# The closing section that combines the two DRAM accumulation totals into the on-chip result rows, with the semaphores around it

A Trainium2 kernel in raw Bass, reviewed for correctness before it was run.

## The reference

~~~python
import numpy as np
import jax
import jax.numpy as jnp
def _softmax(x, axis=-1):
    return jax.nn.softmax(x, axis=axis)
def _gelu(x):
    return jax.nn.gelu(x, approximate=True)
def _silu(x):
    return jax.nn.silu(x)
def _sigmoid(x):
    return jax.nn.sigmoid(x)
def _layernorm(x, axis=-1, eps=1e-05):
    m = jnp.mean(x, axis=axis, keepdims=True)
    v = jnp.var(x, axis=axis, keepdims=True)
    return (x - m) / jnp.sqrt(v + eps)
def _scatter_add(tgt, idx, src, axis=0):
    return tgt.at[idx].add(src)
def _segment_sum(src, seg, n):
    return jax.ops.segment_sum(src, seg, n)
kernel_name = 'mk_decoder_postln_d1_seqx_r4_87b41d'
def setup_inputs(seed: int=0):
    np.random.seed(seed)
    _w = jnp.asarray
    def _rec_inputs():
        import jax
        import jax.numpy as jnp
        _rk = jax.random.key(seed)
        x = 7.22e-05 + 1 * jax.random.normal(jax.random.fold_in(_rk, 1), (32, 128, 256), jnp.float32)
        _lenS = 128 - jax.random.randint(jax.random.fold_in(_rk, 7), (32,), 0, max(1, 128 // 4) + 1, jnp.int32)
        _lenS2 = 128 - jax.random.randint(jax.random.fold_in(_rk, 8), (32,), 0, max(1, 128 // 4) + 1, jnp.int32)
        _ctx_1024P = jax.random.normal(jax.random.fold_in(_rk, 11), (32, 16, 256), jnp.float32)
        _ctx_1024c = jax.random.dirichlet(jax.random.fold_in(_rk, 511), 0.3 * jnp.ones((16,), jnp.float32), (32, 128))
        _ctx_1024t = jnp.einsum('bsk,bkd->bsd', _ctx_1024c, _ctx_1024P)
        _ctx_1024t = _ctx_1024t * jax.lax.rsqrt(jnp.mean(jnp.square(_ctx_1024t)) + 1e-12) * 0.953939
        ctx_1024 = 4.13588e-05 + 0.999923 * (_ctx_1024t + 0.3 * jax.random.normal(jax.random.fold_in(_rk, 611), (32, 128, 256), jnp.float32))
        return (x, ctx_1024)
    x, ctx_1024 = _rec_inputs()
    def _L0_attn_setup():
        import jax, jax.numpy as jnp
        import numpy as np
        NUM_HEADS = 16
        USE_MASKING = True
        NEG_INF = -1000000000.0
        key = jax.random.key(seed)
        k1, k2 = jax.random.split(key)
        B, S, D = (2, 512, 256)
        x = jax.random.normal(k1, (B, S, D), dtype=jnp.float32)
        qkv_weights = jax.random.normal(k2, (D, 3 * D), dtype=jnp.float32) * (1.0 / np.sqrt(D))
        return {'x': x, 'qkv_weights': qkv_weights}
    _L0_attn_all = _L0_attn_setup()
    _L0_attn_in = {k: v for k, v in _L0_attn_all.items() if k in ('qkv_weights',)}
    del _L0_attn_all
    def _L0_xattn_setup():
        import jax, jax.numpy as jnp
        import numpy as np
        EMBED_DIM = 256
        HEAD_DIM = 256
        GAMMA = 0.96875
        THETA = 10000.0
        SCALE_BASE = 512.0
        def _dup_interleave(x):
            return jnp.repeat(x, 2, axis=-1)
        def _rotate_half(x):
            x_even = x[..., ::2]
            x_odd = x[..., 1::2]
            return jnp.stack((-x_odd, x_even), axis=-1).reshape(x.shape)
        def _xpos(x, offset=0, inverse_scale=False):
            l = x.shape[-2]
            half = HEAD_DIM // 2
            scale_vec = (jnp.arange(0, HEAD_DIM, 2, dtype=jnp.float32) + 0.4 * HEAD_DIM) / (1.4 * HEAD_DIM)
            pos = jnp.arange(offset, offset + l, dtype=jnp.float32)
            scale = scale_vec[None, :] ** (pos / SCALE_BASE)[:, None]
            freqs = 1.0 / THETA ** (jnp.arange(half, dtype=jnp.float32) / half)
            sin_in = pos[:, None] * freqs[None, :]
            sin, cos = (jnp.sin(sin_in), jnp.cos(sin_in))
            if inverse_scale:
                scale = 1.0 / scale
            return x * _dup_interleave(cos * scale) + _rotate_half(x) * _dup_interleave(sin * scale)
        def _decay_mask(l, gamma):
            idx = jnp.arange(l, dtype=jnp.float32)
            diff = idx[:, None] - idx[None, :]
            return jnp.where(diff >= 0, gamma ** diff, 0.0)
        key = jax.random.key(seed)
        k1, k2, k3, k4, k5, k6 = jax.random.split(key, 6)
        B, L = (4, 512)
        s = 1.0 / np.sqrt(EMBED_DIM)
        return {'q': jax.random.normal(k1, (B, L, EMBED_DIM), dtype=jnp.float32), 'k': jax.random.normal(k2, (B, L, EMBED_DIM), dtype=jnp.float32), 'v': jax.random.normal(k3, (B, L, EMBED_DIM), dtype=jnp.float32), 'Wq': jax.random.normal(k4, (EMBED_DIM, HEAD_DIM), dtype=jnp.float32) * s, 'Wk': jax.random.normal(k5, (EMBED_DIM, HEAD_DIM), dtype=jnp.float32) * s, 'Wv': jax.random.normal(k6, (EMBED_DIM, HEAD_DIM), dtype=jnp.float32) * s}
    _L0_xattn_all = _L0_xattn_setup()
    _L0_xattn_in = {k: v for k, v in _L0_xattn_all.items() if k in ('Wq', 'Wk', 'Wv')}
    del _L0_xattn_all
    def _L0_ffn_setup():
        import jax, jax.numpy as jnp
        import numpy as np
        D_MODEL = 256
        FFN = 256
        N_EXPERTS = 8
        N_SHARED = 1
        TOP_K = 2
        B, S = (2, 512)
        def _swiglu(h):
            a, b = jnp.split(h, 2, axis=-1)
            return jax.nn.silu(a) * b
        key = jax.random.key(seed)
        ks = jax.random.split(key, 12)
        sc = 0.02
        return {'x': jax.random.normal(ks[0], (B, S, D_MODEL), dtype=jnp.float32), 'gate_w': jax.random.normal(ks[1], (D_MODEL, N_EXPERTS), dtype=jnp.float32) * sc, 'gate_b': jnp.zeros((N_EXPERTS,), dtype=jnp.float32), 'sw1': jax.random.normal(ks[2], (N_SHARED, D_MODEL, 2 * FFN), dtype=jnp.float32) * sc, 'sb1': jnp.zeros((N_SHARED, 2 * FFN), dtype=jnp.float32), 'sw2': jax.random.normal(ks[3], (N_SHARED, FFN, D_MODEL), dtype=jnp.float32) * sc, 'sb2': jnp.zeros((N_SHARED, D_MODEL), dtype=jnp.float32), 'rw1': jax.random.normal(ks[4], (N_EXPERTS, D_MODEL, 2 * FFN), dtype=jnp.float32) * sc, 'rb1': jnp.zeros((N_EXPERTS, 2 * FFN), dtype=jnp.float32), 'rw2': jax.random.normal(ks[5], (N_EXPERTS, FFN, D_MODEL), dtype=jnp.float32) * sc, 'rb2': jnp.zeros((N_EXPERTS, D_MODEL), dtype=jnp.float32)}
    _L0_ffn_all = _L0_ffn_setup()
    _L0_ffn_in = {k: v for k, v in _L0_ffn_all.items() if k in ('gate_w', 'gate_b', 'sw1', 'sb1', 'sw2', 'sb2', 'rw1', 'rb1', 'rw2', 'rb2')}
    del _L0_ffn_all
    return {'x': x, 'ctx_1024': ctx_1024, 'L0_attn_qkv_weights': _L0_attn_in['qkv_weights'], 'L0_xattn_Wq': _L0_xattn_in['Wq'], 'L0_xattn_Wk': _L0_xattn_in['Wk'], 'L0_xattn_Wv': _L0_xattn_in['Wv'], 'L0_ffn_gate_w': _L0_ffn_in['gate_w'], 'L0_ffn_gate_b': _L0_ffn_in['gate_b'], 'L0_ffn_sw1': _L0_ffn_in['sw1'], 'L0_ffn_sb1': _L0_ffn_in['sb1'], 'L0_ffn_sw2': _L0_ffn_in['sw2'], 'L0_ffn_sb2': _L0_ffn_in['sb2'], 'L0_ffn_rw1': _L0_ffn_in['rw1'], 'L0_ffn_rb1': _L0_ffn_in['rb1'], 'L0_ffn_rw2': _L0_ffn_in['rw2'], 'L0_ffn_rb2': _L0_ffn_in['rb2']}
def reference(x, ctx_1024, L0_attn_qkv_weights, L0_xattn_Wq, L0_xattn_Wk, L0_xattn_Wv, L0_ffn_gate_w, L0_ffn_gate_b, L0_ffn_sw1, L0_ffn_sb1, L0_ffn_sw2, L0_ffn_sb2, L0_ffn_rw1, L0_ffn_rb1, L0_ffn_rw2, L0_ffn_rb2):
    import jax
    import jax.numpy as jnp
    def _L0_attn_ref(x, qkv_weights):
        import jax, jax.numpy as jnp
        import numpy as np
        NUM_HEADS = 16
        USE_MASKING = True
        NEG_INF = -1000000000.0
        B, S, D = x.shape
        H = NUM_HEADS
        Dh = D // H
        qkv = jnp.einsum('bsd,de->bse', x, qkv_weights)
        qkv = qkv.reshape(-1, 3 * D)
        pre_q = qkv[:, 0 * D:1 * D].reshape(-1, S, H, Dh)
        pre_k = qkv[:, 1 * D:2 * D].reshape(-1, S, H, Dh)
        pre_v = qkv[:, 2 * D:3 * D].reshape(-1, S, H, Dh)
        q = jnp.transpose(pre_q, (0, 2, 1, 3)).reshape(-1, S, Dh)
        v = jnp.transpose(pre_v, (0, 2, 1, 3)).reshape(-1, S, Dh)
        k = jnp.transpose(pre_k, (0, 2, 3, 1)).reshape(-1, S, Dh)
        scale = jnp.asarray(np.sqrt(Dh), dtype=x.dtype)
        a = jnp.einsum('aib,ajb->aij', q, k) / scale
        if USE_MASKING:
            tril = jnp.tril(jnp.ones((S, S), dtype=x.dtype))[None]
            a = tril * a + NEG_INF * (1.0 - tril)
        a = jax.nn.softmax(a, axis=-1)
        heads = jnp.einsum('aij,ajb->aib', a, v)
        heads = heads.reshape(-1, H, S, Dh)
        heads = jnp.transpose(heads, (0, 2, 1, 3)).reshape(-1, S, D)
        return heads
    def _L0_xattn_ref(q, k, v, Wq, Wk, Wv):
        import jax, jax.numpy as jnp
        import numpy as np
        EMBED_DIM = 256
        HEAD_DIM = 256
        GAMMA = 0.96875
        THETA = 10000.0
        SCALE_BASE = 512.0
        def _dup_interleave(x):
            return jnp.repeat(x, 2, axis=-1)
        def _rotate_half(x):
            x_even = x[..., ::2]
            x_odd = x[..., 1::2]
            return jnp.stack((-x_odd, x_even), axis=-1).reshape(x.shape)
        def _xpos(x, offset=0, inverse_scale=False):
            l = x.shape[-2]
            half = HEAD_DIM // 2
            scale_vec = (jnp.arange(0, HEAD_DIM, 2, dtype=jnp.float32) + 0.4 * HEAD_DIM) / (1.4 * HEAD_DIM)
            pos = jnp.arange(offset, offset + l, dtype=jnp.float32)
            scale = scale_vec[None, :] ** (pos / SCALE_BASE)[:, None]
            freqs = 1.0 / THETA ** (jnp.arange(half, dtype=jnp.float32) / half)
            sin_in = pos[:, None] * freqs[None, :]
            sin, cos = (jnp.sin(sin_in), jnp.cos(sin_in))
            if inverse_scale:
                scale = 1.0 / scale
            return x * _dup_interleave(cos * scale) + _rotate_half(x) * _dup_interleave(sin * scale)
        def _decay_mask(l, gamma):
            idx = jnp.arange(l, dtype=jnp.float32)
            diff = idx[:, None] - idx[None, :]
            return jnp.where(diff >= 0, gamma ** diff, 0.0)
        qh = _xpos(q @ Wq, offset=0, inverse_scale=False)
        kh = _xpos(k @ Wk, offset=0, inverse_scale=True)
        vh = v @ Wv
        L = qh.shape[-2]
        mask = _decay_mask(L, GAMMA)
        scores = jnp.einsum('bld,bmd->blm', qh, kh) * mask[None, :, :]
        return scores @ vh
    def _L0_ffn_ref(x, gate_w, gate_b, sw1, sb1, sw2, sb2, rw1, rb1, rw2, rb2):
        import jax, jax.numpy as jnp
        import numpy as np
        D_MODEL = 256
        FFN = 256
        N_EXPERTS = 8
        N_SHARED = 1
        TOP_K = 2
        B, S = (2, 512)
        def _swiglu(h):
            a, b = jnp.split(h, 2, axis=-1)
            return jax.nn.silu(a) * b
        hs = jnp.einsum('bsd,ndf->nbsf', x, sw1) + sb1[:, None, None, :]
        shared_out = jnp.einsum('nbsf,nfd->bsd', _swiglu(hs), sw2) + sb2.sum(0)
        probs = jax.nn.softmax(x @ gate_w + gate_b, axis=-1)
        topk_probs, topk_idx = jax.lax.top_k(probs, TOP_K)
        cw = jnp.sum(jax.nn.one_hot(topk_idx, N_EXPERTS, dtype=x.dtype) * topk_probs[..., None], axis=2)
        hr = jnp.einsum('bsd,edf->ebsf', x, rw1) + rb1[:, None, None, :]
        out_e = jnp.einsum('ebsf,efd->ebsd', _swiglu(hr), rw2) + rb2[:, None, None, :]
        routed_out = jnp.einsum('ebsd,bse->bsd', out_e, cw)
        return shared_out + routed_out
    x = _layernorm(x + _L0_attn_ref(x, L0_attn_qkv_weights), axis=-1)
    x = _layernorm(x + _L0_xattn_ref(x, ctx_1024, ctx_1024, L0_xattn_Wq, L0_xattn_Wk, L0_xattn_Wv), axis=-1)
    x = _layernorm(x + _L0_ffn_ref(x, L0_ffn_gate_w, L0_ffn_gate_b, L0_ffn_sw1, L0_ffn_sb1, L0_ffn_sw2, L0_ffn_sb2, L0_ffn_rw1, L0_ffn_rb1, L0_ffn_rw2, L0_ffn_rb2), axis=-1)
    return x
_drawn_inputs = setup_inputs
def setup_inputs(seed=0):
    import zlib
    import numpy as np
    out = dict(_drawn_inputs(seed))
    spreads = {'L0_ffn_gate_b': (0.0, 0.561),
     'L0_ffn_sb1': (0.0, 0.8),
     'L0_ffn_sb2': (0.0, 0.352),
     'L0_ffn_rb1': (0.0, 0.8),
     'L0_ffn_rb2': (0.0, 0.99)}
    factors = {'L0_ffn_sw1': 3.098, 'L0_ffn_sw2': 3.075, 'L0_ffn_rw1': 8.0, 'L0_ffn_rw2': 8.0}
    for name, (base, spread) in spreads.items():
        noise = np.random.default_rng([zlib.crc32(name.encode()), seed]).standard_normal(out[name].shape)
        drawn = base * np.exp(spread * noise) if base else spread * noise
        out[name] = jnp.asarray(drawn.astype(out[name].dtype))
    for name, factor in factors.items():
        out[name] = (out[name] * factor).astype(out[name].dtype)
    return out
~~~

## The kernel before

This version passed the check below.

Parts that the change does not touch are left out, as marked.

~~~python
from contextlib import ExitStack
import numpy as np
import concourse.bass as bass
from concourse import mybir
F32 = mybir.dt.float32
BF16 = mybir.dt.bfloat16
U32 = mybir.dt.uint32
I32 = mybir.dt.int32
ALU = mybir.AluOpType
ACT = mybir.ActivationFunctionType
AX_X = mybir.AxisListType.X
P = 128
B, S, D = 32, 128, 256
DC = D // P
H, DH = 16, 16
NU = S // DH
GB = P // DH
NG = B // GB
NE, TOPK, FFN = 8, 2, 256
VW = 32
CG = P // VW
BANK = 512
REGION = B * S + P
TILES = B * S * TOPK // P + NE - 1
IDLE_ROW = NE * REGION
IDLE = TILES - B * S * TOPK // P
XROWS = IDLE_ROW + IDLE * P
PACKET = D + 5
SLOTS = 12
GROUPS = [(lo, 4) for lo in range(0, B - 4, 4)] + [(B - 4, 2), (B - 2, 2)]
MAX_ORDER = (1, 0, 3, 2)
ROWS = B * S
QB = 4
NQ = B // QB
EARLY = 4
EPS = 1e-5
NEG_INF = -1000000000.0
GAMMA, THETA, SCALE_BASE = 0.96875, 10000.0, 512.0
assert S == P and GB * DH == P and H * DH == D
def shape_tables():
# ... lines 41 to 55 left out
    f32 = np.concatenate([ident, decay, rot_cos, rot_sin,
                          np.tile(np.arange(NE), (P, 1)), np.tile(np.arange(NE) * REGION, (P, 1)),
                          i[:, None], np.tile((np.arange(NE)[None, :] <= np.arange(NE)[:, None]).reshape(-1), (P, 1)),
                          np.tile(np.arange(TILES), (P, 1)), np.tile(np.arange(TILES) * P, (P, 1)),
# ... lines 60 to 73 left out
def decoder_kernel(nc, x, ctx_turned, wqkv, xwq, xwk, xwv, gate_w, gate_b, sw1, sb1, sw2, sb2,
                   rw1, biases, rw2, table_f32, table_bf16, x_turned, x_blocks, out):
    ctx = ExitStack()
    with ctx:
        def sb(name, shape, dt=F32):
            return ctx.enter_context(nc.sbuf_tensor(name, shape, dt))
        def sem(name):
            return ctx.enter_context(nc.semaphore(name))
        k_dram = nc.dram_tensor("k_dram", (B, DH, GB, 2 * DH * NU), F32).ap()
        totals = [nc.dram_tensor(f"total{r}", (ROWS + P, D), F32).ap() for r in range(2)]
        x2T_dram = nc.dram_tensor("x2T_dram", (B, P, DC, P), F32).ap()
        sent = nc.dram_tensor("sent", (XROWS, PACKET), F32).ap()
        ps = ctx.enter_context(nc.psum_tensor("ps", [P, 8, BANK], F32))
        SCORE = [ps[:, u, :] for u in range(4)]
        PROBT = ps[:, 4, :]
        HEADS_T = ps[:, 5, :].rearrange("p (x t) -> p x t", t=P)
        HEADS = ps[:, 5, :].rearrange("p (h v) -> p h v", v=VW)
        QV = ps[:, 6, :]
        Q_TURNED = ps[:, 6, 0:D].rearrange("p (r t) -> p r t", t=P)
        SCX = ps[:, 7, 0:P]
        YX = ps[:, 6, 0:D]
        K_TURNED = ps[:, 7, 0:D].rearrange("p (r t) -> p r t", t=P)
        XV = ps[:, 7, D:2 * D]
        TR = ps[:, 7, 0:D]
        GATE = ps[:, 7, D:D + NE]
        PREFIX = ps[:, 7, D + NE:D + 5 * NE].rearrange("p (b e) -> p b e", e=NE)
        TOTAL = ps[:, 7, D + 5 * NE:D + 6 * NE]
# ... lines 101 to 122 left out
        BH, BY = NE * 2 * FFN, NE * D
        attn_only = sb("attn_only", [P, BH + BY])
        taken = [0]
        def take(*dims):
            lo, names = taken[0], "abcd"[:len(dims)]
            taken[0] += int(np.prod(dims))
            assert taken[0] <= BH + BY
            return attn_only[:, lo:taken[0]].rearrange(f"p ({' '.join(names)}) -> p {' '.join(names)}",
                                                       **dict(zip(names, dims)))
        wqkv_sb = take(DC, 3 * D)
# ... lines 133 to 139 left out
        xn = take(2, D)
        w_now = attn_only[:, 0:2 * DC * 2 * FFN].rearrange("p (r c f) -> p r c f", r=2, c=DC)
        SIDE = 2 * FFN // P + D
        side = attn_only[:, BH:BH + 4 * SIDE].rearrange("p (s n) -> p s n", n=SIDE)
        gate_w_sb = sb("gate_w_sb", [P, DC, NE])
        gate_b_sb = sb("gate_b_sb", [P, 3 * NE])
# ... lines 146 to 148 left out
        sb2_sb = sb("sb2_sb", [P, D])
        first_use = sb("first_use", [P, 6 * GB * D])
        def part(n, *dims):
            names = "abcd"[:len(dims)]
            return first_use[:, n * GB * D:(n + 1) * GB * D].rearrange(
                f"p ({' '.join(names)}) -> p {' '.join(names)}", **dict(zip(names, dims)))
        RW1 = NE * DC * 2 * FFN
        rw1_sb = first_use[:, 0:RW1]
        rw2_sb = first_use[:, RW1:RW1 + NE * FFN // P * D]
        assert RW1 + NE * FFN // P * D <= 6 * GB * D
        pT = sb("pT", [P, 4, 4, P])
# ... lines 160 to 199 left out
        base = sb("base", [P, NE])
        place = sb("place", [P, 2, 4, NE])
        mine = sb("mine", [P, 2, 4, TOPK, NE])
        pos = sb("pos", [P, B, TOPK], U32)
# ... lines 204 to 206 left out
        counts_i = sb("counts_i", [P, 2, NE], I32)
        upto = sb("upto", [P, NE, NE])
        passed = sb("passed", [P, TILES, NE])
        skipped = sb("skipped", [1, TILES, NE])
        tile_f = sb("tile_f", [P, 2, TILES])
        tile_e = sb("tile_e", [P, TILES])
        tile_expert = sb("tile_expert", [1, TILES], I32)
        tile_row = sb("tile_row", [1, TILES], I32)
        xg = sb("xg", [P, 4, PACKET])
        weight_part = sb("weight_part", [P, 4])
        weight = sb("weight", [P, 4])
        result_row = sb("result_row", [P, 4], U32)
        xgT = sb("xgT", [P, 2, DC, P])
        sil = attn_only[:, 2 * DC * 2 * FFN:2 * DC * 2 * FFN + 2 * FFN].rearrange("p (r f t) -> p r f t", r=2, f=FFN // P)
        ghT = sb("ghT", [P, 2, FFN // P, P])
        yg = sb("yg", [P, 2, D])
        yw = rot[:, :, :, :].rearrange("p r m t -> p (r m t)").rearrange("p (s d) -> p s d", d=D)
        x2T4 = prob[:, :, :, :].rearrange("p r h t -> p (r h t)").rearrange("p (q b c t) -> p q b c t", q=EARLY, b=QB, c=DC)
        ssil = pT[:, :, :, :].rearrange("p u n t -> p (u n t)").rearrange("p (q f t) -> p q f t", q=2, f=FFN // P)
        sgh = sb("sgh", [P, 2, FFN // P, QB * P])
        fin = first_use[:, 0:B * D].rearrange("p (b d) -> p b d", d=D)
        def odd_of(q):
            lo = q % 4 * QB * D
            return (first_use[:, B * D + lo:B * D + lo + QB * D] if q < 4 else attn_only[:, lo:lo + QB * D]
                    ).rearrange("p (b d) -> p b d", d=D)
        bn3 = sb("bn3", [P, NQ, QB, 6])
        mv3 = sb("mv3", [P, NQ, QB, 2])
        var3 = sb("var3", [P, NQ, QB])
        rstd3 = sb("rstd3", [P, NQ, QB])
        shift3 = sb("shift3", [P, NQ, QB])
        ident_in = sem("ident_in")
        tables_in = sem("tables_in")
        w_in = sem("w_in")
        xw_in = sem("xw_in")
        consts_set = sem("consts_set")
        first_in = [sem(f"first_in{j}") for j in range(4)]
        xTu_in = [sem(f"xTu_in{g}") for g in range(NG)]
        wk_in = sem("wk_in")
        cT_in = [sem("cT_in0"), sem("cT_in1")]
        k_made = sem("k_made")
        kk_set = sem("kk_set")
        k_stored = [sem("k_stored_first"), sem("k_stored_rest")]
        xT_in = [sem("xT_in0"), sem("xT_in1")]
        xn_in = [sem("xn_in0"), sem("xn_in1")]
        kp_in = [sem("kp_in0"), sem("kp_in1")]
        qv_made = sem("qv_made")
# ... lines 253 to 305 left out
        gprob_set = sem("gprob_set")
        top_p_set = sem("top_p_set")
        top_i_set = sem("top_i_set")
        top_f_set = sem("top_f_set")
        pick_set = sem("pick_set")
        picks_set = sem("picks_set")
        place_set = sem("place_set")
        zeros_set = sem("zeros_set")
        part_set = sem("part_set")
        weight_set = sem("weight_set")
        packet_row = sem("packet_row")
        mine_set = sem("mine_set")
        pos_set = sem("pos_set")
        sent_in = [sem(f"sent_in{i}") for i in range(SLOTS)]
        zeros_sent = sem("zeros_sent")
        zeros_put = sem("zeros_put")
        zeros_laid = sem("zeros_laid")
        idle_sent = sem("idle_sent")
        plan_step = sem("plan_step")
        xg_in = [sem(f"xg_in{i}") for i in range(4)]
        row_added = [sem("row_added_even"), sem("row_added_odd")]
        joined = sem("joined")
        xg_turned = sem("xg_turned")
        xgT_set = sem("xgT_set")
        hid_made = sem("hid_made")
        sil_set = sem("sil_set")
        gh_set = sem("gh_set")
        w_first_set = sem("w_first_set")
        w_second_set = sem("w_second_set")
        yg_made = sem("yg_made")
        yg_set = sem("yg_set")
        yw_set = sem("yw_set")
        x2T4_in = [sem(f"x2T4_in{i}") for i in range(EARLY)]
        kept_stored = sem("kept_stored")
        fin_in = [sem(f"fin_in{q}") for q in range(NQ)]
        shid_made = sem("shid_made")
        ssil_set = sem("ssil_set")
        sgh_set = sem("sgh_set")
        sy_made = sem("sy_made")
        sy_added = sem("sy_added")
        bn3_set = sem("bn3_set")
        mv3_set = sem("mv3_set")
        rstd3_set = sem("rstd3_set")
        shift3_set = sem("shift3_set")
        y3_set = sem("y3_set")
        PLAN_STEPS = 15
        TAILS_POOL, TAILS_SP = NE // 4, NE // 4 + 3 * NE // 8
        out_stored = sem("out_stored")
        block = ctx.enter_context(nc.Block())
        FIRST_STEP, END_STEP = -2, group_step(len(GROUPS) - 1) + 5
        def live(t):
            return 0 <= t < B
        def expd_count(t, u):
            return 4 * t + MAX_ORDER.index(u) + 1
        def after(eng, what, count):
            if not isinstance(count, int) or count > 0:
                eng.wait_ge(what, count)
        def kk_of(g):
            return first_use[:, g * GB * D:(g + 1) * GB * D]
        @block.sync
        def _(eng):
# ... lines 367 to 395 left out
            def step(n):
# ... lines 397 to 401 left out
                if live(t):
# ... lines 403 to 407 left out
                    for j in range(GB):
                        lo = 16 * j
                        eng.dma_start(kp[lo:lo + DH, t % 2, j % 2, :, :].rearrange("p a u -> p (a u)"),
                                      k_dram[t, :, j, :]).then_inc(kp_in[t % 2], 16)
                if n in (-1, 0, 1):
# ... lines 413 to 415 left out
                if 2 < n <= 2 + NE // 2:
# ... lines 417 to 419 left out
                    for e in range(2 * (n - 3), 2 * (n - 2)):
                        lo = e * DC * 2 * FFN
                        eng.dma_start(rw1_sb[:, lo:lo + DC * 2 * FFN].rearrange("p (c n) -> p c n", c=DC),
                                      rw1[e].rearrange("(c p) n -> p c n", p=P)).then_inc(ffn_in, 16)
                        lo = e * FFN // P * D
                        eng.dma_start(rw2_sb[:, lo:lo + FFN // P * D].rearrange("p (c n) -> p c n", c=FFN // P),
                                      rw2[e].rearrange("(c p) n -> p c n", p=P)).then_inc(ffn_in, 16)
                t = n - 2
# ... lines 428 to 447 left out
                if live(t):
                    if t >= EARLY * QB:
                        eng.wait_ge(x2b_set, t + 1)
                        eng.dma_start(totals[0][t * S:(t + 1) * S, :], x2b[:, t % 2, :]).then_inc(x2_stored[t % 2], 16)
                    eng.wait_ge(x2T_set, t + 1)
                    eng.dma_start(x2T_dram[t], x2T[:, t % 2, :, :]).then_inc(x2T_stored[t % 2], 16)
# ... lines 454 to 468 left out
            def store_kept(q):
                eng.wait_ge(sy_added, 2 * q + 2)
                eng.dma_start(totals[0][q * QB * S:(q + 1) * QB * S, :].rearrange("(b p) d -> p b d", p=P),
                              kept[:, q * QB:(q + 1) * QB, :]).then_inc(kept_stored, 16)
            for q in range(EARLY - 2):
# ... lines 474 to 486 left out
                row = eng.value_load(tile_row[0:1, bass.ds(i, 1)], min_val=0, max_val=XROWS - P)
                eng.dma_start(xg[:, slot, :], sent[bass.ds(row, P), :]).then_inc(xg_in[slot], 16)
                e = eng.value_load(tile_expert[0:1, bass.ds(i, 1)], min_val=0, max_val=NE - 1)
                eng.dma_start(side[:, slot, :], biases[bass.ds(e * P, P), :]).then_inc(side_in[slot], 16)
            for i in range(3):
                load(i, i)
            for q in range(EARLY - 2, EARLY):
                store_kept(q)
            load(3, 3)
            for i in range(4, 8):
                load(i, i % 4)
                eng.wait_ge(shid_made, 2 * (i - 4) + 2)
                load_turned(EARLY + i - 4)
            with eng.Fori(2, TILES // 4) as k:
                for n in range(4):
                    load(4 * k + n, n)
            for i in range(TILES // 4 * 4, TILES):
                load(i, i % 4)
            for r in range(2):
                eng.wait_ge(row_added[r], 16 * ((TILES + 1 - r) // 2))
            for q in range(NQ):
                for half, place in enumerate((fin[:, q * QB:(q + 1) * QB, :], odd_of(q))):
                    eng.dma_start(place, totals[half][q * QB * S:(q + 1) * QB * S, :].rearrange("(b p) d -> p b d", p=P)
                                  ).then_inc(fin_in[q], 16)
            for q in range(NQ):
                eng.wait_ge(y3_set, (q + 1) * QB)
                eng.dma_start(out[q * QB:(q + 1) * QB].rearrange("b p d -> p b d"), fin[:, q * QB:(q + 1) * QB, :]
                              ).then_inc(out_stored, 16)
            eng.wait_ge(out_stored, 16 * NQ)
        @block.gpsimd
        def _(eng):
            eng.memset(neg_half[:, :], -0.5)
            eng.memset(zeros[:, :], 0.0)
            eng.memset(gate_b_sb[:, NE:3 * NE], 0.0)
            eng.memset(va[:, :, :, :], 0.0).then_inc(consts_set, 1)
            eng.wait_ge(consts_set, 1)
            eng.memset(va[:, :, :, DH:DH + 1], 1.0)
            eng.memset(kp[:, :, :, :, :], 0.0).then_inc(consts_set, 1)
            eng.wait_ge(consts_set, 2)
            def turn_into(t, m, made, done):
                eng.wait_ge(made, 2 * t + 2)
                after(eng, scx_made, t - 1)
                for e in range(2):
                    eng.tensor_tensor(rot[:, t % 2, m + e, :], ra[:, t % 2, m + e, :], rb[:, t % 2, m + 1 - e, :],
                                      ALU.add).then_inc(done, 1)
            def step(n):
                if n == 2:
                    eng.wait_ge(zeros_set, 1)
                    eng.dma_start(sent[IDLE_ROW:XROWS, :].rearrange("(n p) d -> p n d", p=P),
                                  zeros[:, :].unsqueeze(1).broadcast_to([P, IDLE, PACKET])).then_inc(idle_sent, 16)
                    eng.dma_start(totals[0][ROWS:ROWS + P, :], zeros[:, 0:D]).then_inc(idle_sent, 16)
                if n == 8:
                    eng.dma_start(totals[1][:, :].rearrange("(n p) d -> p n d", p=P),
                                  zeros[:, 0:D].unsqueeze(1).broadcast_to([P, B + 1, D])).then_inc(idle_sent, 16)
                t = n - 5
                if live(t):
# ... lines 543 to 545 left out
                    after(eng, x2_stored[t % 2], (t - EARLY * QB) // 2 * 16)
                    eng.tensor_tensor(kept[:, t, :] if t < EARLY * QB else x2b[:, t % 2, :], packets[:, t % SLOTS, 0:D],
                                      sb2_sb[:, :], ALU.add).then_inc(x2b_set, 1)
                for t in sent_at(n):
                    eng.wait_ge(pos_set, group_of(t) + 1)
# ... lines 551 to 572 left out
            def tile_weight(i, slot):
                eng.wait_ge(part_set, i + 1)
                eng.tensor_tensor(weight[:, slot:slot + 1], weight_part[:, slot:slot + 1], xg[:, slot, D + 3:D + 4],
                                  ALU.add).then_inc(weight_set, 1)
            def wait_rows(i, r, added):
                eng.wait_ge(yw_set, i + 1)
                eng.wait_ge(packet_row, i + 1)
                after(eng, row_added[r], 16 * added)
            def add_rows(slot):
                eng.indirect_dma_start(totals[slot % 2], bass.IndirectOffsetOnAxis(ap=result_row[:, slot:slot + 1], axis=0),
                                       yw[:, slot, :], None, compute_op=ALU.add).then_inc(row_added[slot % 2], 16)
            for i in range(2):
                tile_weight(i, i)
            for r in range(2):
                eng.wait_ge(x2_stored[r], 16 * (B - EARLY * QB) // 2)
            eng.wait_ge(idle_sent, 48)
            eng.wait_ge(kept_stored, 16 * EARLY)
            def tiles(k, many=4):
                for n in range(many):
                    i = 4 * k + n
                    wait_rows(i, n % 2, 2 * k + n // 2)
                    tile_weight(i + 2, (n + 2) % 4)
                    add_rows(n)
            tiles(0)
            with eng.Fori(1, TILES // 4) as k:
                tiles(k)
            assert TILES % 4 == 3
            tiles(TILES // 4, 1)
            for i in range(TILES - 2, TILES):
                wait_rows(i, i % 2, i // 2)
                add_rows(i % 4)
            def root(q):
                eng.wait_ge(mv3_set, (q + 1) * (QB + 1))
                eng.tensor_tensor(rstd3[:, q, :], var3[:, q, :], neg_half[:, :], ALU.pow).then_inc(rstd3_set, 1)
            def join(q):
                eng.wait_ge(fin_in[q], 32)
                rows = fin[:, q * QB:(q + 1) * QB, :]
                eng.tensor_tensor(rows, rows, odd_of(q), ALU.add).then_inc(joined, 1)
            join(0)
            join(1)
            root(0)
            join(2)
            root(1)
            join(3)
            root(2)
            join(4)
            join(5)
            root(3)
            join(6)
            root(4)
            join(7)
            root(5)
            root(6)
            root(7)
        @block.tensor
        def _(eng):
            def project_k(g, j, bank):
                for i in range(2):
                    for c in range(DC):
# ... lines 632 to 636 left out
            for g in range(NG - 1):
                eng.wait_ge(xTu_in[g] if g else wk_in, 16)
                for j in range(4):
                    if g == 0:
                        eng.wait_ge(first_in[j], 16)
                    else:
                        eng.wait_ge(kk_set, (g - 1) * 4 + j + 1)
                    project_k(g, j, 4 + j)
# ... lines 645 to 693 left out
            def weigh(t):
# ... lines 695 to 697 left out
                for h in range(H):
                    lo = h % CG * VW
                    mm = eng.matmul(HEADS_T[lo:lo + VW, h // CG, :], va[:, t % 3, h, :],
                                    pT[:, h % 8 // 2, 2 * (h // 8) + h % 2, :], start=True, stop=True)
                mm.then_inc(heads_made, 1)
            def shared_half(q, f, half, bank):
                if f == 0 and half == 0:
                    eng.wait_ge(x2T4_in[q % EARLY], q // EARLY * 16 + 16)
                cols = half * FFN + f * P
                for c in range(DC):
                    mm = eng.matmul(ps[:, bank + half, :].rearrange("p (b t) -> p b t", b=QB),
# ... lines 709 to 883 left out
            XGT = ps[:, 7, 0:D]
# ... lines 885 to 1117 left out
        def _(eng):
# ... lines 1119 to 1144 left out
            def add_eps(t, mv, mv_set):
                eng.wait_ge(mv_set, 2 * t + 1)
                eng.tensor_scalar(mv[:, t % 2, 1:2], mv[:, t % 2, 1:2], EPS, None, ALU.add).then_inc(mv_set, 1)
            def largest_logit(q):
                size = GROUPS[q][1]
# ... lines 1150 to 1156 left out
            def sum_gates(q):
                size = GROUPS[q][1]
                eng.wait_ge(gexp_set, q + 1)
                eng.tensor_reduce(gsum[:, q % 2, 0:size], gexp[:, q % 2, 0:size, :], AX_X, ALU.add).then_inc(gsum_set, 1)
            def invert_gates(q):
                size = GROUPS[q][1]
# ... lines 1163 to 1169 left out
            def top_probs(q):
                lo, size = GROUPS[q]
                eng.wait_ge(gprob_set, q + 1)
                for j in range(size):
                    eng.max(top_p[:, lo + j, :], gprob[:, q % 2, j, :]).then_inc(top_p_set, 1)
            def top_experts(q):
                lo, size = GROUPS[q]
                for j in range(size):
                    eng.wait_ge(top_p_set, lo + j + 1)
                    eng.max_index(top_i[:, q % 2, j, :], top_p[:, lo + j, :], gprob[:, q % 2, j, :]).then_inc(top_i_set, 1)
            def end_packets(q):
                lo, size = GROUPS[q]
                slot = lo % SLOTS
                eng.wait_ge(top_i_set, lo + size)
                eng.tensor_copy(packets[:, slot:slot + size, D + 1:D + 3], top_i[:, q % 2, 0:size, 0:TOPK]).then_inc(top_f_set, 1)
                eng.tensor_copy(packets[:, slot:slot + size, D + 3], top_p[:, lo:lo + size, 0])
                eng.tensor_tensor(packets[:, slot:slot + size, D + 4], top_p[:, lo:lo + size, 1], top_p[:, lo:lo + size, 0],
                                  ALU.subtract)
                eng.tensor_copy(packets[:, slot:slot + size, D], result_rows[:, lo:lo + size])
            def pick_experts(q):
                lo, size = GROUPS[q]
                slot = lo % SLOTS
                eng.wait_ge(top_f_set, q + 1)
                eng.tensor_tensor(pick[:, q % 2, 0:size, :, :],
# ... lines 1194 to 1196 left out
            def count_picks(q):
                size = GROUPS[q][1]
                eng.wait_ge(pick_set, q + 1)
                eng.tensor_tensor(picks[:, q % 2, 0:size, :], pick[:, q % 2, 0:size, 0, :], pick[:, q % 2, 0:size, 1, :],
                                  ALU.add).then_inc(picks_set, 1)
            def places(q):
                size = GROUPS[q][1]
                eng.wait_ge(prefix_made, q + 1)
                eng.wait_ge(base_set, q + 1)
                eng.wait_ge(x1T_set, min(group_step(q) + 2, B))
                eng.tensor_tensor(place[:, q % 2, 0:size, :], PREFIX[:, 0:size, :],
                                  base[:, :].unsqueeze(1).broadcast_to([P, size, NE]), ALU.add).then_inc(place_set, 1)
                eng.wait_ge(place_set, q + 1)
                eng.tensor_tensor(base[:, :], base[:, :], TOTAL, ALU.add).then_inc(base_set, 1)
            def my_places(q):
                size = GROUPS[q][1]
                eng.tensor_tensor(mine[:, q % 2, 0:size, :, :], pick[:, q % 2, 0:size, :, :],
                                  place[:, q % 2, 0:size, :].unsqueeze(2).broadcast_to([P, size, TOPK, NE]),
                                  ALU.mult).then_inc(mine_set, 1)
            def positions(q):
                lo, size = GROUPS[q]
                eng.wait_ge(mine_set, q + 1)
                with nc.allow_low_precision(reason="a whole number below 2**24, summed in float32: exact"):
                    eng.tensor_reduce(pos[:, lo:lo + size, :], mine[:, q % 2, 0:size, :, :], AX_X, ALU.add).then_inc(pos_set, 1)
            def lay_mask(t, u):
                eng.wait_ge(expd, expd_count(t - 1, u))
                eng.tensor_copy(SCORE[u].rearrange("p (h j) -> p h j", j=P), causal_bf).then_inc(near_laid, 1)
            def shared_gate(q, f, bank):
                eng.wait_ge(ssil_set, 2 * q + f + 1)
                after(eng, sy_made, 2 * (q - 2) + 2)
                eng.scalar_tensor_tensor(out=sgh[:, q % 2, f, :], in0=ps[:, bank + 1, :], scalar=sb1_sb[:, 2 + f:3 + f],
                                         in1=ssil[:, q % 2, f, :], op0=ALU.add, op1=ALU.mult).then_inc(sgh_set, 1)
            def add_shared(q, bank):
                if q < EARLY:
                    eng.wait_ge(x2b_set, (q + 1) * QB)
                else:
                    eng.wait_ge(joined, q + 1)
                for i in range(2):
                    rows = (kept if q < EARLY else fin)[:, q * QB + 2 * i:q * QB + 2 * i + 2, :].rearrange("p b d -> p (b d)")
                    eng.wait_ge(sy_made, 2 * q + i + 1)
                    eng.tensor_tensor(rows, ps[:, bank + i, :], rows, ALU.add).then_inc(sy_added, 1)
            def shared_between(n):
                if n == B + 1:
                    shared_gate(0, 0, 0)
                if n == B + 2:
                    shared_gate(0, 1, 2)
                if n == B + 3:
                    shared_gate(1, 0, 0)
                if n == B + 4:
                    add_shared(0, 4)
                if n == B + 5:
                    shared_gate(1, 1, 2)
                if n == B + 6:
                    shared_gate(2, 0, 0)
                if n == B + 7:
                    add_shared(1, 4)
            def step(n):
                t2, t3, t4, t5 = n - 2, n - 3, n - 4, n - 5
# ... lines 1255 to 1260 left out
                if n == 0:
                    for j, bank in enumerate((4, 5, 7)):
                        out_k(NG - 1, j, bank)
                if n == 1:
# ... lines 1265 to 1279 left out
                if live(t2):
                    eng.wait_ge(att_set, t2 + 1)
                    eng.wait_ge(xn_in[r2], t2 // 2 * 16 + 16)
                    eng.tensor_tensor(res1[:, r2, :], att[:, r2, :], xn[:, r2, :], ALU.add).then_inc(res1_set, 1)
                    eng.wait_ge(res1_set, t2 + 1)
                    eng.bn_stats(bn1[:, r2, :], res1[:, r2, :]).then_inc(bn1_set, 1)
                if live(t4):
                    eng.wait_ge(yx_made, t4 + 1)
                    eng.tensor_tensor(res2[:, r4, :], YX, x1[:, r4, :], ALU.add).then_inc(res2_set, 1)
                if live(t2):
                    aggregate(t2, bn1, mv1, bn1_set, mv1_set)
# ... lines 1291 to 1301 left out
                if live(t5):
                    q = group_of(t5)
                    eng.wait_ge(gate_made, t5 + 1)
                    eng.tensor_tensor(gc[:, q % 2, t5 - GROUPS[q][0], :], GATE, gate_b_sb[:, 0:NE], ALU.add).then_inc(gc_set, 1)
                if live(n) and live(n + 1):
                    lay_mask(n + 1, 0)
# ... lines 1308 to 1313 left out
                if live(t4):
                    eng.wait_ge(rstd2_set, t4 + 1)
                    after(eng, sent_in[t4 % SLOTS], t4 // SLOTS * 32)
                    eng.tensor_scalar(packets[:, t4 % SLOTS, 0:D], res2[:, r4, :], mv2[:, r4, 0:1], rstd2[:, r4, :],
                                      ALU.subtract, ALU.mult).then_inc(x2_set, 1)
                for lag, parts in enumerate(((largest_logit, lower_logits),
                                             (sum_gates, invert_gates, gate_probs, top_probs),
                                             (top_experts, end_packets, pick_experts, count_picks),
# ... lines 1322 to 1333 left out
            eng.wait_ge(base_set, len(GROUPS) + 1)
            planned(eng.tensor_scalar(tail_rows[:, :], base[:, :], lane_id, None, ALU.add))
            planned(eng.tensor_tensor(counts[:, 0, :], base[:, :], region_rows, ALU.subtract))
            planned(eng.tensor_scalar(counts_i[:, 0, :], counts[:, 0, :], float(P - 1), None, ALU.add))
            planned(eng.tensor_scalar(counts_i[:, 1, :], counts_i[:, 0, :], P.bit_length() - 1, None, ALU.arith_shift_right))
            planned(eng.tensor_copy(counts[:, 1, :], counts_i[:, 1, :]))
            shared_gate(2, 1, 2)
            planned(eng.tensor_tensor(upto[:, :, :], counts[:, 1, :].unsqueeze(1).broadcast_to([P, NE, NE]),
                                      not_later, ALU.mult))
            planned(eng.tensor_reduce(counts[:, 2, :], upto[:, :, :], AX_X, ALU.add))
            planned(eng.tensor_scalar(counts[:, 3, :], counts[:, 1, :], -float(P), float(REGION), ALU.mult, ALU.add))
            planned(eng.tensor_tensor(passed[:, :, :], counts[:, 2, :].unsqueeze(1).broadcast_to([P, TILES, NE]),
                                      tile_ids.unsqueeze(2).broadcast_to([P, TILES, NE]), ALU.is_le))
            planned(eng.tensor_reduce(tile_f[:, 0, :], passed[:, :, :], AX_X, ALU.add))
            shared_gate(3, 0, 0)
            planned(eng.tensor_scalar(tile_e[:, :], tile_f[:, 0, :], float(NE - 1), None, ALU.min))
            planned(eng.tensor_copy(tile_expert[:, :], tile_e[0:1, :]))
            planned(eng.tensor_tensor(skipped[:, :, :], passed[0:1, :, :],
                                      counts[0:1, 3, :].unsqueeze(1).broadcast_to([1, TILES, NE]), ALU.mult))
            planned(eng.tensor_reduce(tile_f[0:1, 1, :], skipped[:, :, :], AX_X, ALU.add))
            planned(eng.tensor_tensor(tile_row[:, :], tile_f[0:1, 1, :], tile_rows[0:1, :], ALU.add))
            assert steps[0] == PLAN_STEPS
            add_shared(2, 4)
# ... lines 1357 to 1362 left out
            def gated(i, slot, loads, f):
# ... lines 1364 to 1369 left out
                eng.scalar_tensor_tensor(out=ghT[:, r, f, :], in0=ps[:, 2 * r + 1, f * P:(f + 1) * P],
                                         scalar=side[:, slot, FFN // P + f:FFN // P + f + 1], in1=sil[:, r, f, :],
                                         op0=ALU.add, op1=ALU.mult).then_inc(gh_set, 1)
            def weight_parts(i, slot, loads):
                eng.wait_ge(xg_in[slot], loads * 16)
# ... lines 1375 to 1380 left out
            def out_y(i, slot):
                r = slot % 2
                eng.wait_ge(yg_made, i + 1)
                after(eng, yw_set, i - 1)
                eng.tensor_tensor(yg[:, r, :], ps[:, 4 + r, 0:D], side[:, slot, 2 * FFN // P:SIDE], ALU.add).then_inc(yg_set, 1)
            def expert(i):
                return eng.value_load(tile_expert[0:1, bass.ds(i, 1)], min_val=0, max_val=NE - 1)
            def tiles(k, many=4):
                first, last = isinstance(k, int) and k == 0, isinstance(k, int) and k == TILES // 4
# ... lines 1390 to 1392 left out
                    for f in range(FFN // P):
                        gated(i, n, k + 1, f)
                    if not ends:
                        weight_parts(i + 1, (n + 1) % 4, k + 1 + (n + 1) // 4)
                    if not last or n + 2 < many:
                        weights_second(i + 2, n % 2, expert(i + 2))
                    if not (first and n == 0):
                        out_y(i - 1, (n - 1) % 4)
                        rows_of(i - 1, (n - 1) % 4, 2 * k + (n - 3) // 2)
            for i in range(2):
                weights_second(i, i, expert(i))
            weight_parts(0, 0, 1)
            for k in range(2):
                tiles(k)
            with eng.Fori(2, TILES // 4) as k:
                tiles(k)
            tiles(TILES // 4, TILES % 4)
            out_y(TILES - 1, (TILES - 1) % 4)
            rows_of(TILES - 1, (TILES - 1) % 4, (TILES - 1) // 2 - 1)
            def moments(q):
                if q < EARLY:
                    eng.wait_ge(joined, q + 1)
                for b in range(QB):
                    if q >= EARLY:
                        eng.wait_ge(sy_added, 2 * q + b // 2 + 1)
                    eng.bn_stats(bn3[:, q, b, :], fin[:, q * QB + b, :]).then_inc(bn3_set, 1)
                eng.wait_ge(bn3_set, (q + 1) * QB)
                for b in range(QB):
                    eng.bn_aggr(mv3[:, q, b, :], bn3[:, q, b, :]).then_inc(mv3_set, 1)
                eng.wait_ge(mv3_set, (q + 1) * QB + q)
                eng.tensor_scalar(var3[:, q, :], mv3[:, q, :, 1], EPS, None, ALU.add).then_inc(mv3_set, 1)
            def shifts(q):
                eng.wait_ge(rstd3_set, q + 1)
                eng.scalar_tensor_tensor(out=shift3[:, q, :], in0=mv3[:, q, :, 0], scalar=-1.0, in1=rstd3[:, q, :],
                                         op0=ALU.mult, op1=ALU.mult).then_inc(shift3_set, 1)
            assert EARLY == 4 and NQ == 8
            shared_gate(4, 0, 6)
            shared_gate(4, 1, 0)
            shared_gate(5, 0, 6)
            moments(0)
            moments(1)
            shifts(0)
            shared_gate(5, 1, 0)
# ... lines 1436 to 1456 left out
_INS = ['x', 'ctx_1024', 'L0_attn_qkv_weights', 'L0_xattn_Wq', 'L0_xattn_Wk', 'L0_xattn_Wv', 'L0_ffn_gate_w',
        'L0_ffn_gate_b', 'L0_ffn_sw1', 'L0_ffn_sb1', 'L0_ffn_sw2', 'L0_ffn_sb2', 'L0_ffn_rw1', 'L0_ffn_rb1',
        'L0_ffn_rw2', 'L0_ffn_rb2']
def kernel(**inputs):
# ... lines 1461 to 1467 left out
    arrays["table_bf16"] = table_bf16.astype(ml_dtypes.bfloat16)
    rows = arrays["x"]
    arrays["x_turned"] = np.ascontiguousarray(rows.reshape(B, S, DC, P).transpose(0, 3, 2, 1))
    arrays["x_blocks"] = np.ascontiguousarray(rows.reshape(NG, GB, NU, DH, DC, P).transpose(0, 5, 2, 4, 1, 3)
                                              ).reshape(NG, P, NU, DC * GB * DH)
    arrays["ctx_1024"] = np.ascontiguousarray(arrays["ctx_1024"].reshape(B, S, DC, P).transpose(0, 3, 2, 1))
# ... lines 1474 to 1478 left out
    args = [nc.dram_tensor(f"in_{name}", a.shape, mybir.dt.from_np(a.dtype), kind="ExternalInput").ap()
            for name, a in arrays.items()]
    out = nc.dram_tensor("out_0", (B, S, D), F32, kind="ExternalOutput").ap()
    decoder_kernel(nc, *args, out)
    r = _run(nc, [{f"in_{name}": a for name, a in arrays.items()}], core_ids=[0])
    return r.results[0]["out_0"]
~~~

## The change

The closing section must add the even and odd routed totals before the last layer norm. Instead of loading both totals and adding them with a GpSimd `tensor_tensor`, the new version loads `totals[0]` into `fin` from the sync queue. GpSimd then issues an accumulating DMA that adds `totals[1]` on top. This drops the `odd_of` staging areas and the elementwise add. The loads share one counting semaphore, and each accumulating DMA has its own `joined[q]`.

~~~diff
--- before.py
+++ after.py
@@ -224,12 +224,8 @@
         x2T4 = prob[:, :, :, :].rearrange("p r h t -> p (r h t)").rearrange("p (q b c t) -> p q b c t", q=EARLY, b=QB, c=DC)
         ssil = pT[:, :, :, :].rearrange("p u n t -> p (u n t)").rearrange("p (q f t) -> p q f t", q=2, f=FFN // P)
         sgh = sb("sgh", [P, 2, FFN // P, QB * P])
         fin = first_use[:, 0:B * D].rearrange("p (b d) -> p b d", d=D)
-        def odd_of(q):
-            lo = q % 4 * QB * D
-            return (first_use[:, B * D + lo:B * D + lo + QB * D] if q < 4 else attn_only[:, lo:lo + QB * D]
-                    ).rearrange("p (b d) -> p b d", d=D)
         bn3 = sb("bn3", [P, NQ, QB, 6])
         mv3 = sb("mv3", [P, NQ, QB, 2])
         var3 = sb("var3", [P, NQ, QB])
         rstd3 = sb("rstd3", [P, NQ, QB])
@@ -323,9 +319,9 @@
         idle_sent = sem("idle_sent")
         plan_step = sem("plan_step")
         xg_in = [sem(f"xg_in{i}") for i in range(4)]
         row_added = [sem("row_added_even"), sem("row_added_odd")]
-        joined = sem("joined")
+        joined = [sem(f"joined{q}") for q in range(NQ)]
         xg_turned = sem("xg_turned")
         xgT_set = sem("xgT_set")
         hid_made = sem("hid_made")
         sil_set = sem("sil_set")
@@ -336,9 +332,9 @@
         yg_set = sem("yg_set")
         yw_set = sem("yw_set")
         x2T4_in = [sem(f"x2T4_in{i}") for i in range(EARLY)]
         kept_stored = sem("kept_stored")
-        fin_in = [sem(f"fin_in{q}") for q in range(NQ)]
+        fin_in = sem("fin_in")
         shid_made = sem("shid_made")
         ssil_set = sem("ssil_set")
         sgh_set = sem("sgh_set")
         sy_made = sem("sy_made")
@@ -504,11 +500,11 @@
                 load(i, i % 4)
             for r in range(2):
                 eng.wait_ge(row_added[r], 16 * ((TILES + 1 - r) // 2))
             for q in range(NQ):
-                for half, place in enumerate((fin[:, q * QB:(q + 1) * QB, :], odd_of(q))):
-                    eng.dma_start(place, totals[half][q * QB * S:(q + 1) * QB * S, :].rearrange("(b p) d -> p b d", p=P)
-                                  ).then_inc(fin_in[q], 16)
+                eng.dma_start(fin[:, q * QB:(q + 1) * QB, :],
+                              totals[0][q * QB * S:(q + 1) * QB * S, :].rearrange("(b p) d -> p b d", p=P)
+                              ).then_inc(fin_in, 16)
             for q in range(NQ):
                 eng.wait_ge(y3_set, (q + 1) * QB)
                 eng.dma_start(out[q * QB:(q + 1) * QB].rearrange("b p d -> p b d"), fin[:, q * QB:(q + 1) * QB, :]
                               ).then_inc(out_stored, 16)
@@ -604,11 +600,12 @@
             def root(q):
                 eng.wait_ge(mv3_set, (q + 1) * (QB + 1))
                 eng.tensor_tensor(rstd3[:, q, :], var3[:, q, :], neg_half[:, :], ALU.pow).then_inc(rstd3_set, 1)
             def join(q):
-                eng.wait_ge(fin_in[q], 32)
-                rows = fin[:, q * QB:(q + 1) * QB, :]
-                eng.tensor_tensor(rows, rows, odd_of(q), ALU.add).then_inc(joined, 1)
+                eng.wait_ge(fin_in, 16 * (q + 1))
+                eng.dma_start(fin[:, q * QB:(q + 1) * QB, :],
+                              totals[1][q * QB * S:(q + 1) * QB * S, :].rearrange("(b p) d -> p b d", p=P),
+                              accum_op=ALU.add).then_inc(joined[q], 16)
             join(0)
             join(1)
             root(0)
             join(2)
@@ -1229,9 +1226,9 @@
             def add_shared(q, bank):
                 if q < EARLY:
                     eng.wait_ge(x2b_set, (q + 1) * QB)
                 else:
-                    eng.wait_ge(joined, q + 1)
+                    eng.wait_ge(joined[q], 16)
                 for i in range(2):
                     rows = (kept if q < EARLY else fin)[:, q * QB + 2 * i:q * QB + 2 * i + 2, :].rearrange("p b d -> p (b d)")
                     eng.wait_ge(sy_made, 2 * q + i + 1)
                     eng.tensor_tensor(rows, ps[:, bank + i, :], rows, ALU.add).then_inc(sy_added, 1)
@@ -1410,9 +1407,9 @@
             out_y(TILES - 1, (TILES - 1) % 4)
             rows_of(TILES - 1, (TILES - 1) % 4, (TILES - 1) // 2 - 1)
             def moments(q):
                 if q < EARLY:
-                    eng.wait_ge(joined, q + 1)
+                    eng.wait_ge(joined[q], 16)
                 for b in range(QB):
                     if q >= EARLY:
                         eng.wait_ge(sy_added, 2 * q + b // 2 + 1)
                     eng.bn_stats(bn3[:, q, b, :], fin[:, q * QB + b, :]).then_inc(bn3_set, 1)
~~~

## The check

The check is the build for the chip, then a run in the instruction-level simulator with its race detector on. The run must end, and the outputs must be finite and agree with the reference within bounds. The ways it can end:

A. it passes
B. a data race: two accesses to the same memory (SBUF, PSUM or DRAM) that nothing orders, a PSUM bank conflict among them
C. a semaphore race: a wait that different increments can meet, or an increment or clear that is not ordered with a wait and can change what the wait sees
D. deadlock or hang: instructions wait on each other for ever, whether the build finds the cycle, the simulator stops, or the run times out
E. NaN or inf turns up in an output or on the way
F. wrong values: finite, but they differ from the reference by more than the check allows
G. a read of memory that was never written or still holds another tile's data, or an access out of bounds
H. the build refuses the kernel: no space, an operand or instruction that the hardware rules do not allow, or a check of the builder such as low-precision accumulation
I. the chip stops the program with an error

## The review, before the run

**Semaphore `fin_in`, the place that deserves the least trust.** The sync engine waits once on `row_added` and then issues eight loads with nothing between them. Each ends in `.then_inc(fin_in, 16)`. No wait separates load q from load q+1, so all eight can be in flight on one semaphore.

GpSimd's `join(q)` waits with `eng.wait_ge(fin_in, 16 * (q + 1))`, that is 16, 32, ..., 128. Only 128 is the total. The value 16 for `join(0)` can be made of increments from loads 1 to 7.

The Trainium skill's page "DMA: Bandwidth & Descriptors" says a DMA's 16 counts come from engines that finish independently. It also says completion is not FIFO per issuing engine. Its advice is one semaphore per in-flight slot.

Concretely, if load 0 has landed 15 of its 16 shares and load 1 has landed one, the sum is 16 and `join(0)` starts. The accumulating DMA then reads and rewrites `fin[:, 0:4, :]` while load 0 may still write there. An add could be overwritten or made onto old expert weights. Seven of the eight waits are ambiguous in this way.

The earlier code had `fin_in[q]` with two loads and a wait for 32, the full total of that semaphore.

The rest of the visible kernel keeps the same discipline:
- `first_in[j]`, `xTu_in[g]` and `xg_in[slot]` are split per transfer or slot.
- `idle_sent` is awaited at 48 for three DMAs.
- `kept_stored` is awaited at `16 * EARLY`, its total.
- `out_stored` is awaited at `16 * NQ`, its total.
- `row_added[r]` is awaited before the next scatter of that parity.

`fin_in` is the only visible partial wait on a semaphore with several DMAs outstanding.

**`joined[q]`.** One DMA, one increment of 16, and one wait of 16 in either `add_shared` (q ≥ 4) or `moments` (q < 4). This is unambiguous. The accumulating DMAs may overlap, but they have separate semaphores and disjoint `fin` rows.

**Order of `totals[1]` reads.** GpSimd no longer has sync read the odd half for it. Sync waits for `16 * ((TILES + 1 - r) // 2)` on both `row_added` semaphores before any load. TILES is 71, so these are 36 and 35 scatters. Any `fin_in` increment therefore follows every scatter, even when it comes from the wrong load. The initial zero fill is covered by `idle_sent` at 48. Safe.

**`totals[0]` reads.** GpSimd waited for `x2_stored` and `kept_stored` before the scatters, and sync waited for the scatters. Safe and unchanged.

**Reuse of `first_use`.** `fin` overlays the old expert weights. The loads still come after all scatters, which depend on the last tile's results. The removed `odd_of` areas only reduce aliasing.

**Deadlock.** `root(0)` waits for `moments(0)`, which waits for `joined[0]`, issued earlier. The later `join` and `root` order is unchanged, and a DMA issue does not hold GpSimd until it finishes. All counts are reached: 8 × 16 = 128.

**Build.** The accumulate is issued from GpSimd, as the same skill page requires. Both sides are fp32 `[128, 4, 256]` with a contiguous last dimension. The destination names each element once. Semaphore count is unchanged: `fin_in` drops from eight to one and `joined` grows from one to eight. The keyword `accum_op` is not used elsewhere in the visible code, which leaves a small risk.

**Numerics.** The fp32 sum has the same two operands, so it agrees when the transfers are ordered.

**Uninitialised memory.** `fin` and both totals are fully written. `moments` and `add_shared` wait for the join of their own quarter.

The likely first report is a wait on `fin_in` that increments of different loads can satisfy. A data race on `fin` is the same fault seen from the memory side.

A 0.10, B 0.10, C 0.72, D 0.01, E 0.01, F 0.02, G 0.01, H 0.02, I 0.01

Forecast: C

## The result

The version failed with a semaphore race.

~~~text
SemaphoreRace: Pool (I-2186) waits for semaphore $244 fin_in >= 16, which can be met by SP (I-1305) (incremented it to 16) and also by SP (I-1312) (incremented it to 128): on hardware the wait may pass after either.
~~~

## The repair

A later version passed the same check. Against the failing version:

~~~diff
--- before.py
+++ after.py
@@ -314,32 +314,34 @@
         pos_set = sem("pos_set")
         sent_in = [sem(f"sent_in{i}") for i in range(SLOTS)]
         zeros_sent = sem("zeros_sent")
         zeros_put = sem("zeros_put")
         zeros_laid = sem("zeros_laid")
         idle_sent = sem("idle_sent")
         plan_step = sem("plan_step")
         xg_in = [sem(f"xg_in{i}") for i in range(4)]
         row_added = [sem("row_added_even"), sem("row_added_odd")]
-        joined = [sem(f"joined{q}") for q in range(NQ)]
+        joined = sent_in[0:NQ]
+        def joined_count(q):
+            return 32 * len(range(q, B, SLOTS)) + 16
         xg_turned = sem("xg_turned")
         xgT_set = sem("xgT_set")
         hid_made = sem("hid_made")
         sil_set = sem("sil_set")
         gh_set = sem("gh_set")
         w_first_set = sem("w_first_set")
         w_second_set = sem("w_second_set")
         yg_made = sem("yg_made")
         yg_set = sem("yg_set")
         yw_set = sem("yw_set")
         x2T4_in = [sem(f"x2T4_in{i}") for i in range(EARLY)]
         kept_stored = sem("kept_stored")
-        fin_in = sem("fin_in")
+        fin_in = [sem(f"fin_in{q}") for q in range(NQ)]
         shid_made = sem("shid_made")
         ssil_set = sem("ssil_set")
         sgh_set = sem("sgh_set")
         sy_made = sem("sy_made")
         sy_added = sem("sy_added")
         bn3_set = sem("bn3_set")
         mv3_set = sem("mv3_set")
         rstd3_set = sem("rstd3_set")
         shift3_set = sem("shift3_set")
@@ -497,19 +499,19 @@
                 for n in range(4):
                     load(4 * k + n, n)
             for i in range(TILES // 4 * 4, TILES):
                 load(i, i % 4)
             for r in range(2):
                 eng.wait_ge(row_added[r], 16 * ((TILES + 1 - r) // 2))
             for q in range(NQ):
                 eng.dma_start(fin[:, q * QB:(q + 1) * QB, :],
                               totals[0][q * QB * S:(q + 1) * QB * S, :].rearrange("(b p) d -> p b d", p=P)
-                              ).then_inc(fin_in, 16)
+                              ).then_inc(fin_in[q], 16)
             for q in range(NQ):
                 eng.wait_ge(y3_set, (q + 1) * QB)
                 eng.dma_start(out[q * QB:(q + 1) * QB].rearrange("b p d -> p b d"), fin[:, q * QB:(q + 1) * QB, :]
                               ).then_inc(out_stored, 16)
             eng.wait_ge(out_stored, 16 * NQ)
         @block.gpsimd
         def _(eng):
             eng.memset(neg_half[:, :], -0.5)
             eng.memset(zeros[:, :], 0.0)
@@ -595,19 +597,19 @@
             assert TILES % 4 == 3
             tiles(TILES // 4, 1)
             for i in range(TILES - 2, TILES):
                 wait_rows(i, i % 2, i // 2)
                 add_rows(i % 4)
             def root(q):
                 eng.wait_ge(mv3_set, (q + 1) * (QB + 1))
                 eng.tensor_tensor(rstd3[:, q, :], var3[:, q, :], neg_half[:, :], ALU.pow).then_inc(rstd3_set, 1)
             def join(q):
-                eng.wait_ge(fin_in, 16 * (q + 1))
+                eng.wait_ge(fin_in[q], 16)
                 eng.dma_start(fin[:, q * QB:(q + 1) * QB, :],
                               totals[1][q * QB * S:(q + 1) * QB * S, :].rearrange("(b p) d -> p b d", p=P),
                               accum_op=ALU.add).then_inc(joined[q], 16)
             join(0)
             join(1)
             root(0)
             join(2)
             root(1)
             join(3)
@@ -1221,19 +1223,19 @@
             def shared_gate(q, f, bank):
                 eng.wait_ge(ssil_set, 2 * q + f + 1)
                 after(eng, sy_made, 2 * (q - 2) + 2)
                 eng.scalar_tensor_tensor(out=sgh[:, q % 2, f, :], in0=ps[:, bank + 1, :], scalar=sb1_sb[:, 2 + f:3 + f],
                                          in1=ssil[:, q % 2, f, :], op0=ALU.add, op1=ALU.mult).then_inc(sgh_set, 1)
             def add_shared(q, bank):
                 if q < EARLY:
                     eng.wait_ge(x2b_set, (q + 1) * QB)
                 else:
-                    eng.wait_ge(joined[q], 16)
+                    eng.wait_ge(joined[q], joined_count(q))
                 for i in range(2):
                     rows = (kept if q < EARLY else fin)[:, q * QB + 2 * i:q * QB + 2 * i + 2, :].rearrange("p b d -> p (b d)")
                     eng.wait_ge(sy_made, 2 * q + i + 1)
                     eng.tensor_tensor(rows, ps[:, bank + i, :], rows, ALU.add).then_inc(sy_added, 1)
             def shared_between(n):
                 if n == B + 1:
                     shared_gate(0, 0, 0)
                 if n == B + 2:
                     shared_gate(0, 1, 2)
@@ -1402,19 +1404,19 @@
             for k in range(2):
                 tiles(k)
             with eng.Fori(2, TILES // 4) as k:
                 tiles(k)
             tiles(TILES // 4, TILES % 4)
             out_y(TILES - 1, (TILES - 1) % 4)
             rows_of(TILES - 1, (TILES - 1) % 4, (TILES - 1) // 2 - 1)
             def moments(q):
                 if q < EARLY:
-                    eng.wait_ge(joined[q], 16)
+                    eng.wait_ge(joined[q], joined_count(q))
                 for b in range(QB):
                     if q >= EARLY:
                         eng.wait_ge(sy_added, 2 * q + b // 2 + 1)
                     eng.bn_stats(bn3[:, q, b, :], fin[:, q * QB + b, :]).then_inc(bn3_set, 1)
                 eng.wait_ge(bn3_set, (q + 1) * QB)
                 for b in range(QB):
                     eng.bn_aggr(mv3[:, q, b, :], bn3[:, q, b, :]).then_inc(mv3_set, 1)
                 eng.wait_ge(mv3_set, (q + 1) * QB + q)
                 eng.tensor_scalar(var3[:, q, :], mv3[:, q, :, 1], EPS, None, ALU.add).then_inc(mv3_set, 1)
~~~

## Which parts matter

Each of these was run through the same check:

- only the part of the repair at lines 323 to 323 (from `joined = [sem(f"joined{q}") for q in range(NQ)]`) of the failing version: failed with a semaphore race, as before
- the repair without its part at lines 1230 to 1230 (from `eng.wait_ge(joined[q], 16)`) of the failing version: failed with a data race ("RaceCondition: Single-core race (core 0) / READ(first_use) without proper synchronization with prior op WRITE(first_use) that updates fin_in4 to 16, but this READ only waited on fin_in4 >= 0. The prior op is SDMA packets on HWDGE queue of SP (qSPDynamicHW) engines 0,1,2,3,4,5,6,7,8,9,10,11,12,13,14,15 (#603 on engine 0). / Prior Instruction I-1309 :  SP DMACopy out=[dt.float32@first_use_set+4096:[[12288, 128], [256, 4], [1, 256]]] in=[dt.float32@total0_set+524288:[[256, 128], [32768, 4], [1, 256]]] queue=qSPDynamicHW mode=Copy oob_is_err=True cce_op=AluO")
- the repair without its part at lines 1411 to 1411 (from `eng.wait_ge(joined[q], 16)`) of the failing version: failed with a data race ("RaceCondition: Single-core race (core 0) / READ(first_use) without proper synchronization with prior op WRITE(first_use) that updates sent_in0 to 112, but this READ only waited on sent_in0 >= 96. The prior op is SDMA packets on SWDGE queue 0 (qPoolDynamic) engines 0,1,2,3,4,5,6,7,8,9,10,11,12,13,14,15 (#140 on engine 0). / Prior Instruction I-2186 :  PL DMACopy wait:S[fin_in0]>=16 out=[dt.float32@first_use_set:[[12288, 128], [256, 4], [1, 256]]] in=[dt.float32@total1_set:[[256, 128], [32768, 4], [1, 256]]] queue=qPoolDynamic mode=Copy oob_is_err=True cce")

## Why

**The fault.** After its two waits on `row_added`, the sync engine issues eight loads into `fin`, one per quarter q. Each ends in `.then_inc(fin_in, 16)`. Nothing between them makes one load wait for the one before, so all eight can be in flight on one semaphore. GpSimd's `join(q)` waits with `eng.wait_ge(fin_in, 16 * (q + 1))`, which gives 16, 32, up to 128.

**How the message arises.** The tool names I-1305, which took `fin_in` to 16, and I-1312, which took it to 128. These fit the first and the eighth load. The waiter is I-2186. The last partial run prints that same number with `wait:S[fin_in0]>=16` and reading `total1_set`, so it is `join(0)`. It means "load 0 has landed", but a count of 16 does not say whose increments made it up.

**The arithmetic.** A DMA's 16 is made of increments from engines that finish independently. Suppose one engine has not finished load 0 and the other 15 have run ahead. They can contribute up to 15 × 8 = 120 counts, so every threshold up to 112 can be met while part of load 0 is missing. Only 128, the sum of all increments, is certain. The accumulating DMA of `join(0)` may then touch `fin[:, 0:4, :]` while load 0 still writes it.

**What cures it.** Three lines of the repair do:
- `fin_in = [sem(f"fin_in{q}") for q in range(NQ)]`
- `).then_inc(fin_in[q], 16)`
- `eng.wait_ge(fin_in[q], 16)`

Each semaphore now has one load, and the wait is for its full total. This is a real ordering, not a silenced check.

**What the other lines do.** `joined = sent_in[0:NQ]` and `joined_count(q)` do not touch the race. The part at line 323 alone failed with the semaphore race as before. These lines let the joins reuse semaphores that the packet sends have finished with. For q = 0 to 7, `range(q, B, SLOTS)` has three members, so the count is 3 × 32 + 16 = 112.

Once the semaphores are shared, the two waits must carry that count. With 16 left in `add_shared`, the earlier sends have already met it. The run reports a read of `first_use` not ordered after the load that takes `fin_in4` to 16. With 16 left in `moments`, the read is known to follow only `sent_in0 >= 96`, while the accumulate takes it to 112. Both data races come from a half-applied reuse, not from the original fault.

**Why the reuse may be there.** Eight `fin_in` plus eight own `joined` semaphores make 16, against nine in the failing version. The message puts `fin_in` at $244, and eleven more are declared from `shid_made` to `out_stored`. If numbers follow declaration order, the last is 255, and the core has 256. Seven more would not fit. This is inferred, not run.

**Not settled.** Splitting `fin_in` while keeping separate `joined` semaphores was not run. Whether waits after the first would also have been reported is not shown, because the message names only the first.

## On a chip

Yes, it could do harm: the Trainium skill's page "DMA: Bandwidth & Descriptors" says that two DMAs in flight on one semaphore can let a wait pass before the earlier one has fully landed, and reports stale data seen on trn2 from this. Here an accumulate could add onto old bytes, or its sum could be overwritten by the late load. No chip run of this kernel is shown.

## The review in hindsight

The review was right. The step that decided it was the remark that no wait separates load q from load q+1, followed by the test that "Only 128 is the total". Comparing each threshold with the sum of increments that can be in flight separates the safe wait from the seven unsafe ones. It also compared `fin_in` with the earlier per-quarter wait for 32, a full total.

There is one limited gap. It noted "Semaphore count is unchanged", which is right, but did not ask what splitting `fin_in` again would cost next to eight `joined` semaphores, which the repair avoids by reusing `sent_in`. That did not bear on the forecast.

## What to carry to other kernels

When a change merges several DMA semaphores into one counter, compare each wait with the sum of all increments, landed or in flight, that may have been issued by then. A wait below that sum on unordered DMAs does not identify which transfer finished; give each its own semaphore or wait for the full total. When a finished semaphore is reused for a new purpose without being reset, each new wait must add the earlier total, as the two runs with a leftover 16 show.
